# A change to a kernel

A Trainium2 kernel in raw Bass. Each change is traced through the code before it is run; then its result is given, and at the end why.

## The inputs

From the reference program:

~~~python
kernel_name = 'mk_xattn_ffn_d2_seqx_r4_8ca3ec'
~~~

The reference program's inputs, by name, type and shape:

~~~text
x: float32 [64, 128, 256]
ctx_1024: float32 [64, 128, 256]
L0_xattn_Wq: float32 [256, 256]
L0_xattn_bq: float32 [256]
L0_xattn_Wk: float32 [256, 256]
L0_xattn_bk: float32 [256]
L0_xattn_Wv: float32 [256, 256]
L0_xattn_bv: float32 [256]
L0_xattn_Wo: float32 [256, 256]
L0_xattn_bo: float32 [256]
L0_ffn_ln1_w: float32 [256]
L0_ffn_ln1_b: float32 [256]
L0_ffn_ln2_w: float32 [256]
L0_ffn_ln2_b: float32 [256]
L0_ffn_smha_sim: float32 [256, 8]
L0_ffn_smha_gates: float32 [8]
L0_ffn_q_proj: float32 [8, 256, 128]
L0_ffn_k_proj: float32 [8, 256, 128]
L0_ffn_v_proj: float32 [8, 256, 128]
L0_ffn_o_proj: float32 [8, 128, 256]
L0_ffn_moe_sim: float32 [256, 8]
L0_ffn_moe_gates: float32 [8]
L0_ffn_w1: float32 [8, 256, 256]
L0_ffn_w2: float32 [8, 256, 256]
L1_xattn_Wq: float32 [256, 256]
L1_xattn_bq: float32 [256]
L1_xattn_Wk: float32 [256, 256]
L1_xattn_bk: float32 [256]
L1_xattn_Wv: float32 [256, 256]
L1_xattn_bv: float32 [256]
L1_xattn_Wo: float32 [256, 256]
L1_xattn_bo: float32 [256]
L1_ffn_router_w: float32 [8, 256]
L1_ffn_router_b: float32 [8]
L1_ffn_expert_w: float32 [8, 256, 256]
L1_ffn_expert_b: float32 [8, 256]
~~~

## The kernel

This version passes the check below. Parts that the changes do not touch are left out, as marked.

~~~python
from collections import namedtuple
from contextlib import ExitStack
import numpy as np
import concourse.bass as bass
from concourse import mybir
F32 = mybir.dt.float32
F32R = mybir.dt.float32r
BF16 = mybir.dt.bfloat16
U32 = mybir.dt.uint32
I32 = mybir.dt.int32
ALU = mybir.AluOpType
ACT = mybir.ActivationFunctionType
AX = mybir.AxisListType
P = 128
# ... lines 15 to 19 left out
HID = 128
UH = 4
UNITS = H // UH
# ... lines 23 to 32 left out
def wait(eng, sem, value):
    if isinstance(value, int) and value <= 0:
        return
    eng.wait_ge(sem, value)
# ... lines 37 to 43 left out
    def __init__(self, nc, before=None):
        self.nc, self.before = nc, before
# ... lines 46 to 53 left out
def constants():
# ... lines 55 to 85 left out
    return {
        "ident": np.eye(P),
# ... lines 88 to 109 left out
def layouts(a):
# ... lines 111 to 128 left out
    qkv = np.concatenate([a[f"L0_ffn_{n}_proj"] for n in "qkv"], 2)
    columns = {**a, "L1_ffn_router_w": a["L1_ffn_router_w"].T}
    expert_b = a["L1_ffn_expert_b"].reshape(E * C)
    return {
# ... lines 133 to 138 left out
        "weights1": np.concatenate([on_partitions(w) for w in qkv] + [w for w in a["L0_ffn_o_proj"]], 1),
# ... lines 140 to 143 left out
def busy(pe, S, bank, count):
    for _ in range(count):
        pe.matmul(S.bank[bank], S.before16, S.before16.unsqueeze(1).broadcast_to([P, 4, P]), start=True, stop=True)
# ... lines 147 to 183 left out
    sb = lambda name, shape, dt=F32: mem.enter_context(nc.sbuf_tensor(f"route_{name}", shape, dt))
# ... lines 185 to 188 left out
def route_banks(S):
    xT_ps = [S.bank[n].rearrange("p (k t) -> p k t", k=KT) for n in (0, 1)]
    dotsT_ps = [S.bank[n][0:E, 0:2 * P] for n in (6, 3)]
    dots_ps = [S.bank[n][:, 0:2 * GROUP * E].rearrange("p (s e) -> p s e", s=2 * GROUP) for n in (2, 7)]
    return xT_ps, dotsT_ps, dots_ps, S.bank[2][:, 0:E]
# ... lines 194 to 198 left out
def turn_x(pe, S, X, p):
    wait(pe, X.xT_kept, p - 1)
    for k in range(KT):
        for s in range(2):
            last = pe.transpose(route_banks(S)[0][p % 2][:, k, s * P:(s + 1) * P], S.x[:, 2 * p + s, k * P:(k + 1) * P],
                                S.ident[:])
# ... lines 205 to 211 left out
def turn_dots(pe, S, X, p):
# ... lines 213 to 215 left out
    for s in range(2):
        last = pe.transpose(route_banks(S)[2][p // GROUP % 2][:, 2 * (p % GROUP) + s, :],
                            X.dotsT[:, p % 2, s * P:(s + 1) * P], S.ident[0:E, 0:E])
    last.then_inc(X.dots_made, 1)
def keep_x(act, S, X, p):
    act.wait_ge(X.xT_made, p + 1)
    wait(act, X.dotsT_made, p - 1)
    act.activation(X.xT[:, p % 2], route_banks(S)[0][p % 2], ACT.Copy).then_inc(X.xT_kept, 1)
def keep_dots(act, S, X, p):
    act.wait_ge(X.dotsT_made, p + 1)
    wait(act, X.dots_made, p - 1)
    act.activation(X.dotsT[:, p % 2], route_banks(S)[1][p % 2], ACT.Copy).then_inc(X.dotsT_kept, 1)
# ... lines 228 to 244 left out
def attention(nc, S, L, ctx_dram, W, bias, counted, load_next, signals, first, next_norms, next_table, x_dram=None, R=None, X=None):
# ... lines 246 to 251 left out
    with ExitStack() as mem:
        def sb(name, shape, dt=F32):
            return mem.enter_context(nc.sbuf_tensor(f"{L}_{name}", shape, dt))
# ... lines 255 to 264 left out
        probsT = sb("probsT", [P, UNITS, UH, P])
# ... lines 266 to 270 left out
        score_bank = [S.bank[u].rearrange("p (h k) -> p h k", h=UH) for u in range(UNITS)]
        pT_ps = [S.bank[n].rearrange("p (h k) -> p h k", h=UH) for n in (4, 0, 4, 4)]
        o_ps = S.bank[5].rearrange("p (z m q) -> p z m q", z=2, m=KT)
        nT_ps, k_ps = (S.bank[6].rearrange("p (k t) -> p k t", k=KT) for _ in range(2))
        v_ps = S.bank[6].rearrange("p (s c) -> p s c", s=2)
        q_ps = S.bank[7].rearrange("p (k t) -> p k t", k=KT)
        y_ps = S.bank[7].rearrange("p (s c) -> p s c", s=2)
# ... lines 278 to 285 left out
        pT_made, pT_ready, pv_done, o_kept = sem("pT_made"), sem("pT_ready"), sem("pv_done"), sem("o_kept")
# ... lines 287 to 307 left out
        with nc.Block() as block:
# ... lines 309 to 339 left out
            def _(pe):
                def turn_n(p):
                    wait(pe, n_ready, p + 1)
                    wait(pe, v_ready, p)
                    for k in range(KT):
                        for s in range(2):
                            last = pe.transpose(nT_ps[:, k, s * P:(s + 1) * P],
                                                normed[:, s, k * P:(k + 1) * P], S.ident[:])
# ... lines 348 to 382 left out
                def score(p, b, s):
                    for q16, k16, start in ((S.hide_q16, S.hide_k16, True), (S.rest_q16, rest_k16, False)):
                        for u in range(UNITS):
# ... lines 386 to 388 left out
                            if start and u == 0:
                                wait(pe, pT_ready, UP * p + UNITS * (s - 1) + 2)
# ... lines 391 to 403 left out
                def turn_p(p, k):
                    wait(pe, exp_done, UP * p + k + 1)
                    if k % UNITS != 1:
                        wait(pe, pT_ready, UP * p + k - (k % UNITS == 2))
                    for i in range(UH):
                        last = pe.transpose(pT_ps[k % UNITS][:, i, :], probs[:, k % UNITS, i, :], S.ident[:])
                    last.then_inc(pT_made, 1)
                def times_v(p, b, k):
                    s, u = divmod(k, UNITS)
                    m, e = divmod(u, 2)
                    wait(pe, pT_ready, UP * p + k + 1)
# ... lines 415 to 418 left out
                    for i in range(UH):
                        last = pe.matmul(o_ps[32 * i:32 * (i + 1), 0, m, :], v_pad[:, b, s, e, UH * m + i, :],
                                         probsT[:, u, i, :], start=u == 0, stop=True, skip_group_check=True)
                    last.then_inc(pv_done, 1)
                def turn_recip(p, s):
                    pe.wait_ge(recip_spread, 2 * p + s + 1)
                    for m in range(KT):
                        last = pe.transpose(o_ps[:, 1, m, :], recip_wide[:, s, m, :], S.ident[:])
# ... lines 427 to 489 left out
            def _(act):
# ... lines 491 to 503 left out
                def round_n(p):
                    act.wait_ge(tn_ready, p + 1)
                    wait(act, q_made, 2 * p)
                    act.activation(nT[0][:], nT_ps, ACT.Copy).then_inc(nhi_ready, 1)
                def round_c(p, b):
                    act.wait_ge(ctx_loaded[b], 8 * (p - b) + 16)
                    wait(act, v_made, p - 1)
                    act.activation(cT[0][:, b].rearrange("p k t -> p (k t)"), ctx_in[:, b], ACT.Copy
# ... lines 512 to 548 left out
                def round_w(n):
                    hi, _, src = pieces[BY_ORDER[n]]
                    act.activation(hi, src, ACT.Copy).then_inc(whi_ready, 1)
# ... lines 552 to 584 left out
            def _(dve):
# ... lines 586 to 603 left out
                def keep_p(p, k):
                    dve.wait_ge(pT_made, UP * p + k + 1)
                    wait(dve, pv_done, UP * p + k - UNITS + 1)
                    dve.tensor_copy(probsT[:, k % UNITS], pT_ps[k % UNITS]).then_inc(pT_ready, 1)
# ... lines 608 to 611 left out
                def keep_o(p, s):
# ... lines 613 to 616 left out
                    dve.tensor_copy(o_raw[:, s].rearrange("p z c -> p (z c)"), S.bank[5]).then_inc(o_kept, 1)
# ... lines 618 to 734 left out
            def _(pool):
# ... lines 736 to 759 left out
                def normalize(p, s):
                    n = 2 * p + s
                    pool.wait_ge(o_kept, n + 1)
                    wait(pool, y_made, 2 * p)
                    wait(pool, o_ready, n)
                    hi, lo = (t[:, s].rearrange("p k t -> p (k t)") for t in oT)
                    pool.tensor_tensor(o_sb[:], o_raw[:, s, 0, :], o_raw[:, s, 1, :], ALU.mult)
                    pool.tensor_tensor(hi, o_raw[:, s, 0, :], o_raw[:, s, 1, :], ALU.mult).then_inc(o_done, 1)
                    pool.wait_ge(o_done, n + 1)
                    pool.tensor_tensor(lo, o_sb[:], hi.bitcast(F32), ALU.subtract).then_inc(o_ready, 1)
                def step(p, b):
# ... lines 771 to 773 left out
                    if not is_(p, 0):
                        normalize(p - 1, 1)
# ... lines 776 to 778 left out
                    normalize(p, 0)
# ... lines 780 to 796 left out
                normalize(NP - 1, 1)
def measure_gate(dve, chain, G, bank, squared, n):
    dve.wait_ge(squared, n + 1)
    chain.then(dve.tensor_copy(G.norm[:], bank[:, 0:E]))
    chain.then(dve.tensor_tensor(G.norm[:], bank[:, E:2 * E], G.norm[:], ALU.add))
# ... lines 802 to 824 left out
    n = [at]
    def then(ins):
        n[0] += 1
        ins.then_inc(step, 1)
        dve.wait_ge(step, T.steps * index + n[0])
    return then
def gate_before(S, dve, T, G, dots, step, index):
    then = gate_chain(dve, T, step, index, 0)
    each = range(T.n)
    ts, stt = dve.tensor_scalar, dve.scalar_tensor_tensor
    if T.summed:
        for i in each:
            last = stt(T.logit[:, i, :], dots[:, i, :], T.rnorm[:, i:i + 1], G.gates[:], ALU.mult, ALU.subtract)
    else:
        for i in each:
            last = stt(T.partial[:, i, :], dots[:, i, E:2 * E], T.rnorm[:, i:i + 1], G.gates[:], ALU.mult, ALU.subtract)
        then(last)
        for i in each:
            last = stt(T.logit[:, i, :], dots[:, i, 0:E], T.rnorm[:, i:i + 1], T.partial[:, i, :], ALU.mult, ALU.add)
    then(last)
    dve.memset(S.carrier[:, 1:2], 0.0)
    for i in each:
        last = dve.max(T.best[:, i, :], T.logit[:, i, :])
    then(last)
    for i in each:
        second = T.best[:, i, 1:2]
        stt(T.tied[:, i, :], T.logit[:, i, :], second, S.rank[:, i, :], ALU.is_ge, ALU.mult)
        ts(T.above[:, i, :], T.logit[:, i, :], second, 2.0 * E, ALU.is_gt, ALU.mult)
    then(ts(T.none[:], T.best[:, :, 0], 0.0, None, ALU.is_le))
    then(dve.tensor_tensor(T.key[:], T.tied[:], T.above[:], ALU.add))
    dve.memset(S.carrier[:, 1:2], 0.0)
    for i in each:
        last = dve.max(T.order[:, i, :], T.key[:, i, :])
    then(last)
def gate_after(dve, T, out, exp_done, step, index, ready):
    then = gate_chain(dve, T, step, index, T.half)
    each = range(T.n)
    ts = dve.tensor_scalar
    for i in each:
        last = ts(T.active[:, i, :], T.key[:, i, :], T.order[:, i, 1:2], T.none[:, i:i + 1], ALU.is_ge, ALU.mult)
    then(last)
    then(dve.scalar_tensor_tensor(T.active[:], T.logit[:], 0.0, T.active[:], ALU.is_gt, ALU.add))
    dve.wait_ge(exp_done, index + 1)
    then(dve.scalar_tensor_tensor(T.exp[:], T.exp[:], 1.0, T.active[:], ALU.max, ALU.mult))
    then(dve.tensor_reduce(T.total[:], T.exp[:], AX.X, ALU.add))
    then(dve.reciprocal(T.total[:], T.total[:]))
    for i in each:
        last = ts(out[:, i, :], T.exp[:, i, :], T.total[:, i:i + 1], None, ALU.mult)
    last.then_inc(ready, 1)
def parities(eng, count, step, ahead=2, begin=0, unrolled=False):
    if unrolled:
        for n in range(begin, count):
            step(n, n % 2)
        return
    for n in range(begin, ahead):
        step(n, n % 2)
    if count > ahead + 4:
        with eng.Fori(ahead // 2, count // 2 - 2) as i:
            for b in range(2):
                step(2 * i + b, b)
    for n in range(max(ahead, count - 4), count):
        step(n, n % 2)
def mixture_attention(nc, S, L, W, G, ln_w, ln_b, next_ln, hs_dram, load_next, signals):
    NS = S.n_seq
    late, early = slice(NS - 4, NS), slice(0, NS - 2)
    Q3 = 3 * HID
    ORDER = (3, 0, 1, 2, 5, 4, 7, 6)
    with ExitStack() as mem:
        def sb(name, shape, dt=F32):
            return mem.enter_context(nc.sbuf_tensor(f"{L}_{name}", shape, dt))
        sem = lambda name: signals.sem(f"{L}_{name}")
        normed = S.ffn_normed
        square = sb("square", [P, C])
        nT = [sb("nT_hi", [P, 2, KT, P], F32R), sb("nT_lo", [P, 2, KT, P], F32R)]
        T = gate_tiles(sb, 1, True)
        rw = sb("rw", [P, 2, 1, E])
        rw_out = sb("rw_out", [P, 2, E])
        qkv = sb("qkv", [P, 2, Q3])
        qkv_odd = sb("qkv_odd", [P, 2, Q3])
        qkv_part = sb("qkv_part", [P, 3, Q3])
# ... lines 905 to 911 stand in the diff
        out_part = sb("out_part", [P, 3, C])
        nT_ps = S.bank[0][:, 0:C].rearrange("p (k t) -> p k t", k=KT)
# ... lines 914 to 926 stand in the diff
        late_step, late_root, late_ready = sem("late_step"), sem("late_root"), sem("late_ready")
        next_step, next_root = sem("next_step"), sem("next_root")
        BY_POOL = (5, 7, 9)
        hs_stored = [sem("hs_even_stored"), sem("hs_odd_stored")]
        next_loaded_rows, next_normed, next_scaled = sem("next_rows_loaded"), sem("next_normed"), sem("next_scaled")
        def weight_ready(pe, n):
            if n in BY_POOL:
                pe.wait_ge(wlo_by_pool, BY_POOL.index(n) + 1)
            else:
                pe.wait_ge(wlo_ready, n + 1 - sum(m < n for m in BY_POOL))
        has = lambda s, ahead: not any(is_(s, NS - 1 - d) for d in range(ahead))
        with nc.Block() as block:
            @block.sync
            def _(sp):
                signals.clear_before(sp)
                sp.wait_ge(wlo_ready, len(W.pieces) - len(BY_POOL))
                sp.wait_ge(wlo_by_pool, len(BY_POOL))
                next_loaded = load_next(sp)
                def load_first_rows():
                    sp.wait_ge(M.tn_ready, NS)
                    sp.wait_ge(M.squared, NS)
                    for b in range(2):
                        sp.wait_ge(hs_stored[b], 8 * (NS - 2))
                    sp.dma_start(normed[:], hs_dram[0:2].rearrange("s t c -> t s c")).then_inc(next_loaded_rows, 16)
                def step(s, b):
                    if is_(s, NS - 2):
                        load_first_rows()
                    sp.wait_ge(M.o_even_added, 4 * (s + 1))
                    sp.dma_start(hs_dram[bass.ds(s, 1)].rearrange("s t c -> (s t) c"), hs[:, b]
                                 ).then_inc(hs_stored[b], 16)
                parities(sp, NS, step)
                for b in range(2):
                    sp.wait_ge(hs_stored[b], 8 * NS)
                wait(sp, *next_loaded)
            @block.tensor
            def _(pe):
                def turn_n(s, b):
                    pe.wait_ge(M.n_ready, s + 1)
                    wait(pe, M.nlo_ready, s)
                    for k in range(KT):
                        last = pe.transpose(nT_ps[:, k, :], normed[:, b, k * P:(k + 1) * P], S.ident[:])
                    last.then_inc(M.tn_ready, 1)
                def project_first(s, b):
                    pe.wait_ge(M.nlo_ready, s + 1)
                    wait(pe, M.first_read, s)
                    wait(pe, M.gate_step, T.steps * (s - 1) + T.logit_made)
                    for k in range(KT):
                        last = mm3(pe, first_bank, [t[:, b, k, :] for t in nT], [w[1][:, k, :] for w in (W.hi, W.lo)],
                                   k == 0, k == KT - 1)
                    last.then_inc(M.first_made, 1)
                def project(s, b, e):
                    if e % 2 == 0:
                        wait(pe, M.even_added, 4 * s + e // 2)
                    else:
                        wait(pe, M.odd_read, 3 * s + e // 2 - 1)
                    for k in range(KT):
                        last = mm3(pe, q_bank[e % 2], [t[:, b, k, :] for t in nT],
                                   [w[e][:, k, :] for w in (W.hi, W.lo)], k == 0, k == KT - 1)
                    last.then_inc((M.q_even_made, M.q_odd_made)[e % 2], 1)
                def turn_qk(s, b):
                    pe.wait_ge(M.even_added, 4 * (s + 1))
                    wait(pe, M.alo_ready, s)
                    for n in range(2):
                        last = pe.transpose(qkT_ps[:, n, :], qkv[:, b, n * HID:(n + 1) * HID], S.ident[:])
# ... lines 991 to 997 stand in the diff
                    wait(pe, M.pT_ready, s)
# ... lines 999 to 1008 stand in the diff
                    by_dve = n in (0, 3)
                    if by_dve:
                        wait(pe, M.o_even_added, 4 * s + (2 if n else 0))
                    else:
                        wait(pe, M.o_odd_read, 4 * s + 2 * (n - 1))
                    mm3(pe, S.bank[6 if by_dve else 7], [t[:] for t in aT],
                        [w[:, 2 * n:2 * n + 2, :].rearrange("p e c -> p (e c)") for w in (W.o_hi, W.o_lo)],
                        True, True).then_inc(M.o_even_made if by_dve else M.o_odd_made, 1)
                def step(s, b):
                    first, one, two, three = is_(s, 0), has(s, 1), has(s, 2), has(s, 3)
                    for e in range(E):
                        if e == 2:
                            if two:
                                project_first(s + 2, b)
                        elif one:
                            project(s + 1, 1 - b, ORDER[e])
                        if e == 1:
                            turn_qk(s, b)
                        if e == 2:
                            score(s)
                        if e == 4:
# ... lines 1030 to 1037 stand in the diff
                        if e in (0, 2, 3, 5) and not first:
                            project_out(s - 1, {0: 1, 2: 0, 3: 2, 5: 3}[e])
                        if e == E - 1 and three:
                            turn_n(s + 3, 1 - b)
                turn_n(0, 0)
                weight_ready(pe, 1)
                project_first(0, 0)
                turn_n(1, 1)
                for e in range(E):
                    if e == 2:
                        project_first(1, 1)
                    else:
                        weight_ready(pe, 2 + e - (e > 2))
                        project(0, 0, ORDER[e])
                turn_n(2, 0)
                parities(pe, NS, step, 4)
                for n in (1, 0, 2, 3):
                    project_out(NS - 1, n)
            @block.scalar
            def _(act):
                def norm(s, b):
                    wait(act, M.tn_ready, s - 1)
                    act.activation(normed[:, b, :], S.x[:, s, :], ACT.Identity, bias=S.shift2[:, bass.ds(s, 1)],
                                   scale=S.rstd2[:, bass.ds(s, 1)]).then_inc(M.n_made, 1)
                def first_ln(s):
                    wait(act, M.o_even_added, 4 * (s - 1) + 1)
                    act.activation(y[:], S.x[:, s, :], ACT.Identity, bias=S.shift[:, bass.ds(s, 1)],
                                   scale=S.rstd[:, bass.ds(s, 1)]).then_inc(M.y_ready, 1)
                def squares(s, b):
                    act.wait_ge(M.n_ready, s + 1)
                    wait(act, M.guarded, s)
                    act.activation(square[:], normed[:, b, :], ACT.Square, accum_out=T.square_sum[:]).then_inc(M.squared, 1)
                def round_n(s, b):
                    act.wait_ge(M.tn_ready, s + 1)
                    wait(act, M.q_even_made, 4 * (s - 1))
                    act.activation(nT[0][:, b], nT_ps, ACT.Copy).then_inc(M.nhi_ready, 1)
                def gate_exp(s):
                    act.wait_ge(M.gate_step, T.steps * s + T.logit_made)
                    act.activation(T.exp[:], T.logit[:], ACT.Exp).then_inc(M.gate_exp, 1)
                def weigh_odd(s, b, e):
                    if e == 1:
                        act.wait_ge(M.first_made, s + 1)
                        act.wait_ge(M.gate_ready, s + 1)
                        wait(act, M.even_added, 4 * (s - 1))
                        act.activation(qkv_odd[:, b, :], first_bank[:, 0:Q3], ACT.Copy, scale=rw[:, b, 0, e:e + 1]
                                       ).then_inc(M.first_read, 1)
                    else:
                        act.wait_ge(M.q_odd_made, 3 * s + e // 2)
                        wait(act, M.odd_added, 3 * (s - 1) + {3: 2, 5: 1, 7: 3}[e])
                        act.activation(qkv_part[:, e // 2 - 1, :], q_bank[1], ACT.Copy, scale=rw[:, b, 0, e:e + 1]
                                       ).then_inc(M.odd_read, 1)
                def keep_qk(s):
                    act.wait_ge(M.turned, s + 1)
                    wait(act, M.scored, s)
                    act.activation(qkT[:, 0, :], qkT_ps[:, 0, :], ACT.Copy, scale=-float(HID) ** -0.5)
                    act.activation(qkT[:, 1, :], qkT_ps[:, 1, :], ACT.Copy).then_inc(M.qkT_ready, 1)
                def exps(s):
                    act.wait_ge(M.max_ready, s + 1)
                    wait(act, M.pT_made, s)
                    wait(act, M.recip_done, s)
                    act.activation(probs[:], masked[:], ACT.Exp, bias=neg_max[:], scale=-1.0, accum_out=row_sum[:]).then_inc(M.exp_done, 1)
                def keep_p(s):
                    act.wait_ge(M.pT_made, s + 1)
# ... lines 1101 to 1107 stand in the diff
                    act.wait_ge(M.o_odd_made, 2 * s + n)
                    for i in range(2):
                        at = 2 * (n - 1) + i
                        if at == 0:
                            act.wait_ge(M.kept, s + 1)
                            wait(act, M.o_even_added, 4 * (s - 1) + 3)
                            out = hs_odd[:]
                        else:
                            wait(act, M.o_odd_added, 4 * (s - 1) + (1, 3, 4)[at - 1])
# ... lines 1117 to 1131 stand in the diff
                        weigh_odd(s + 1, 1 - b, 1)
                        weigh_odd(s + 1, 1 - b, 3)
                    if not first:
                        weigh_out(s - 1, 1 - b, 1)
                    keep_qk(s)
                    exps(s)
                    if two:
                        gate_exp(s + 2)
                    if not first:
                        weigh_out(s - 1, 1 - b, 2)
                    if one:
                        weigh_odd(s + 1, 1 - b, 5)
                    keep_p(s)
                    if three:
                        squares(s + 3, 1 - b)
                    if one:
                        weigh_odd(s + 1, 1 - b, 7)
                    round_a(s)
                    first_ln(s)
                    if is_(s, 3):
                        act.wait_ge(late_ready, 1)
                def round_w(n):
                    hi, _, src = W.pieces[n]
                    act.activation(hi, src, ACT.Copy).then_inc(whi_ready, 1)
                norm(0, 0)
                round_w(0)
                round_w(1)
                norm(1, 1)
                round_n(0, 0)
                squares(0, 0)
                for n in range(2, 5):
                    round_w(n)
                round_n(1, 1)
                gate_exp(0)
                squares(1, 1)
                for n in range(5, 8):
                    round_w(n)
                weigh_odd(0, 0, 1)
                weigh_odd(0, 0, 3)
                round_w(8)
                gate_exp(1)
                norm(2, 0)
                weigh_odd(0, 0, 5)
                weigh_odd(0, 0, 7)
                squares(2, 0)
                for n in range(9, 11):
                    round_w(n)
                parities(act, NS, step, 4, unrolled=True)
                weigh_out(NS - 1, 1, 1)
                act.wait_ge(next_step, VAR_STEPS)
                act.activation(S.root[:, early], S.var[:, early], ACT.Sqrt).then_inc(next_root, 1)
                weigh_out(NS - 1, 1, 2)
                act.activation(S.warm[:], S.one, ACT.Gelu)
            @block.vector
            def _(dve):
                def rest_n(s, b):
                    dve.wait_ge(M.nhi_ready, s + 1)
                    dve.tensor_tensor(nT[1][:, b], nT_ps, nT[0][:, b].bitcast(F32), ALU.subtract).then_inc(M.nlo_ready, 1)
                def guard(s):
                    dve.wait_ge(M.squared, s + 1)
                    wait(dve, M.rooted, s)
                    dve.tensor_scalar(T.squared[:], T.square_sum[:], 1e-24, None, ALU.max).then_inc(M.guarded, 1)
                def gate_first(s):
                    dve.wait_ge(M.first_made, s + 1)
                    dve.wait_ge(M.rooted, s + 1)
                    gate_before(S, dve, T, G, dots_ps.unsqueeze(1), M.gate_step, s)
                def gate_last(s, b):
                    wait(dve, M.odd_read, 3 * (s - 1))
                    wait(dve, M.kept, s - 1)
                    gate_after(dve, T, rw[:, b], M.gate_exp, M.gate_step, s, M.gate_ready)
                def weigh_even(s, b, e):
                    n = 4 * s + e // 2
                    dve.wait_ge(M.q_even_made, n + 1)
                    wait(dve, M.even_added, n)
                    if e == 0:
                        dve.wait_ge(M.gate_ready, s + 1)
                        dve.wait_ge(M.first_read, s + 1)
                        wait(dve, M.attn_made, s - 1)
                    if e == E - 2:
                        dve.wait_ge(M.odd_added, 3 * (s + 1))
                    dve.scalar_tensor_tensor(qkv[:, b, :], q_bank[0], rw[:, b, 0, e:e + 1],
                                             (qkv_odd if e in (0, E - 2) else qkv)[:, b, :], ALU.mult, ALU.add
                                             ).then_inc(M.even_added, 1)
                def row_max(s):
                    dve.wait_ge(M.scored, s + 1)
                    wait(dve, M.exp_done, s)
                    dve.memset(S.carrier[:, 0:1], 0.0)
                    dve.tensor_tensor_reduce(masked[:], scores, S.hidden[:], 1.0, LARGEST, ALU.add, ALU.min, neg_max[:]
                                             ).then_inc(M.max_ready, 1)
# ... lines 1221 to 1231 stand in the diff
                def weigh_out(s, b, n):
                    dve.wait_ge(M.o_even_made, 2 * s + (2 if n else 1))
                    for i in range(2):
                        at = 4 * s + (2 if n else 0) + i
                        wait(dve, M.o_even_added, at)
                        if n == 0 and i == 0:
                            dve.wait_ge(M.y_ready, s + 1)
                            dve.wait_ge(M.kept, s + 1)
                        if n == 3 and i == 0:
                            dve.wait_ge(M.o_odd_added, 4 * (s + 1))
                        if n == 3 and i == 1:
                            wait(dve, M.x_added, s - 1)
                            wait(dve, hs_stored[b], 8 * (s - b))
                        out = hs[:, b, :] if n and i else hs_even[:]
                        term = hs_even if i else hs_odd if n else y
                        dve.scalar_tensor_tensor(out, o_bank[0][:, i, :], rw_out[:, b, 2 * n + i:2 * n + i + 1],
                                                 term[:], ALU.mult, ALU.add).then_inc(M.o_even_added, 1)
                def stats(s, b):
                    dve.wait_ge(M.o_even_added, 4 * (s + 1))
                    dve.bn_stats(S.stats[:, s, :], hs[:, b, :])
                def step(s, b):
                    first, one, two, three = is_(s, 0), has(s, 1), has(s, 2), has(s, 3)
                    if two:
                        rest_n(s + 2, b)
                    if one:
                        weigh_even(s + 1, 1 - b, 0)
                    row_max(s)
                    if two:
                        gate_first(s + 2)
                    if not first:
# ... lines 1262 to 1273 stand in the diff
                    if three:
                        guard(s + 3)
                    rest_a(s)
                    if one:
                        weigh_even(s + 1, 1 - b, 6)
                    if isinstance(s, int) and s < 4:
                        late_norms(s)
                def affine_first():
                    dve.wait_ge(M.n_made, 1)
                    dve.tensor_tensor(normed[:, 0, :], normed[:, 0, :], ln_w[:], ALU.mult).then_inc(M.scaled, 1)
                    dve.wait_ge(M.scaled, 1)
                    dve.tensor_tensor(normed[:, 0, :], normed[:, 0, :], ln_b[:], ALU.add).then_inc(M.n_ready, 1)
                def norm_next():
                    dve.wait_ge(next_loaded_rows, 16)
                    for n in range(2):
                        dve.tensor_scalar(normed[:, n, :], normed[:, n, :], S.mean[:, n:n + 1], S.rstd[:, n:n + 1],
                                          ALU.subtract, ALU.mult).then_inc(next_normed, 1)
                def affine_next():
                    w, b = (t[:].unsqueeze(1).broadcast_to([P, 2, C]) for t in next_ln)
                    dve.wait_ge(next_normed, 2)
                    dve.tensor_tensor(normed[:], normed[:], w, ALU.mult).then_inc(next_scaled, 1)
                    dve.wait_ge(next_scaled, 1)
                    dve.tensor_tensor(normed[:], normed[:], b, ALU.add).then_inc(next_scaled, 1)
                    dve.wait_ge(next_scaled, 2)
                def rest_w(n):
                    hi, lo, src = W.pieces[n]
                    dve.wait_ge(whi_ready, n + 1)
                    dve.tensor_tensor(lo, src, hi.bitcast(F32), ALU.subtract).then_inc(wlo_ready, 1)
                late_chain = Norm(dve, late_step)
                def late_norms(s):
                    if s == 0:
                        mean_steps(late_chain, S, late)
                    if s == 1:
                        var_steps(late_chain, S, late)
                    if s == 2:
                        dve.wait_ge(late_root, 1)
                        second_steps(late_chain, S, late)
                    if s == 3:
                        dve.wait_ge(late_root, 2)
                        late_chain.then(dve.tensor_tensor(S.rstd2[:, late], S.root[:, late], S.rstd[:, late], ALU.mult))
                        shift_by(dve, S, late, S.shift, S.rstd)
                        shift_by(dve, S, late, S.shift2, S.rstd2).then_inc(late_ready, 1)
                affine_first()
                rest_w(0)
                rest_w(1)
                rest_n(0, 0)
                guard(0)
                rest_w(2)
                rest_w(3)
                gate_first(0)
                rest_n(1, 1)
                guard(1)
                gate_last(0, 0)
                rest_w(4)
                weigh_even(0, 0, 0)
                gate_first(1)
                rest_w(6)
                gate_last(1, 1)
                weigh_even(0, 0, 2)
                rest_w(8)
                weigh_even(0, 0, 4)
                weigh_even(0, 0, 6)
                guard(2)
                rest_w(10)
                parities(dve, NS, step, 4, unrolled=True)
                dve.wait_ge(M.y_ready, NS)
                chain = Norm(dve, next_step)
                mean_steps(chain, S, early)
                var_steps(chain, S, early)
                weigh_out(NS - 1, 1, 0)
                dve.wait_ge(next_root, 1)
                chain.then(dve.reciprocal(S.rstd[:, early], S.root[:, early]))
                norm_next()
                weigh_out(NS - 1, 1, 3)
                stats(NS - 1, 1)
                affine_next()
            @block.gpsimd
            def _(pool):
                def root(s):
                    pool.wait_ge(M.guarded, s + 1)
# ... lines 1354 to 1360 left out
                def add_odd(s, b, n):
# ... lines 1362 to 1365 left out
                    elif n == 1:
                        pool.wait_ge(M.even_added, 4 * s + 3)
                        out, left, right = qkv_odd[:, b, :], qkv_part[:, 0, :], qkv[:, b, :]
# ... lines 1369 to 1372 left out
                def add_out(s, n):
                    wait(pool, M.o_odd_added, 4 * s + n)
                    if n == 1:
                        pool.wait_ge(M.o_even_added, 4 * s + 2)
                    else:
                        pool.wait_ge(M.o_odd_read, 4 * s + (2, 0, 3, 4)[n])
                    term = (out_part[:, 0, :], hs_even[:], out_part[:, 1, :], out_part[:, 2, :])[n]
                    pool.tensor_tensor(hs_odd[:], hs_odd[:], term, ALU.add).then_inc(M.o_odd_added, 1)
                def add_hs(s, b):
                    pool.wait_ge(M.o_even_added, 4 * (s + 1))
# ... lines 1383 to 1426 left out
def mixture_mlp(nc, S, L, W, G, ln_w, ln_b, hs_dram, load_next, signals):
# ... lines 1428 to 1431 left out
    with ExitStack() as mem:
        def sb(name, shape, dt=F32):
            return mem.enter_context(nc.sbuf_tensor(f"{L}_{name}", shape, dt))
        sem = lambda name: signals.sem(f"{L}_{name}")
        normed = S.ffn_normed
        square = S.bank[7].rearrange("p (s c) -> p s c", s=2)
        nT = [sb("nT_hi", [P, 2, KT, 2 * P], F32R), sb("nT_lo", [P, 2, KT, 2 * P], F32R)]
        T = gate_tiles(sb, 2, False)
        rw = sb("rw", [P, 2, 2, E])
# ... lines 1441 to 1446 left out
        nT_ps = S.bank[0].rearrange("p (k t) -> p k t", k=KT)
        dots_ps = S.bank[1][:, 0:4 * E].rearrange("p (s e) -> p s e", s=2)
        up_bank = [S.bank[2], S.bank[3]]
        dotsT_ps = S.bank[6][0:2 * E, 0:2 * P]
        down_bank = [S.bank[4], S.bank[5]]
        names = ("n_made scaled n_ready squared guarded rooted tn_ready nhi_ready nlo_ready dotsT_made dotsT_kept dots_made gate_step gate_exp "
                 "gate_ready up_made inter_ready ihi_ready ilo_ready down_made added stats_done").split()
        M = named(**{n: sem(n) for n in names})
# ... lines 1455 to 1465 left out
        with nc.Block() as block:
# ... lines 1467 to 1482 left out
            def _(pe):
                def turn_n(p):
                    wait(pe, M.n_ready, p)
                    wait(pe, M.nlo_ready, p)
                    for k in range(KT):
                        for s in range(2):
                            last = pe.transpose(nT_ps[:, k, s * P:(s + 1) * P], normed[:, s, k * P:(k + 1) * P], S.ident[:])
# ... lines 1490 to 1500 left out
                def turn_dots():
                    for s in range(2):
                        last = pe.transpose(dots_ps[:, s, :], dotsT[:, s * P:(s + 1) * P], S.ident[0:2 * E, 0:2 * E])
# ... lines 1504 to 1552 left out
            def _(act):
                def round_n(p, b):
                    act.wait_ge(M.tn_ready, p + 1)
                    wait(act, M.up_made, E * (p - 1))
                    act.activation(nT[0][:, b], nT_ps, ACT.Copy).then_inc(M.nhi_ready, 1)
# ... lines 1558 to 1563 left out
                def keep_dots(p):
                    act.wait_ge(M.dotsT_made, p + 1)
                    wait(act, M.dots_made, p)
                    act.activation(dotsT[:], dotsT_ps, ACT.Copy).then_inc(M.dotsT_kept, 1)
# ... lines 1568 to 1587 left out
                def round_w(n):
                    hi, _, src = W.pieces[n]
                    act.activation(hi, src, ACT.Copy).then_inc(whi_ready, 1)
# ... lines 1591 to 1604 left out
            def _(dve):
# ... lines 1606 to 1625 left out
                def gate_last(p, b):
                    gate_after(dve, T, rw[:, b], M.gate_exp, M.gate_step, p, M.gate_ready)
# ... lines 1628 to 1633 left out
                def add(p, b, e):
                    n = E * p + e
                    dve.wait_ge(M.down_made, n + 1)
                    if e == 0:
                        dve.wait_ge(M.gate_ready, p + 1)
                    wait(dve, M.added, 2 * n)
                    out = down_bank[e % 2].rearrange("p (s c) -> p s c", s=2)
                    for s in range(2):
                        dve.scalar_tensor_tensor(total[:, b, s, :], out[:, s, :], rw[:, b, s, e:e + 1],
# ... lines 1643 to 1743 left out
def routed_experts(nc, S, L, W, R, X, bias_dram, out_dram, signals):
# ... lines 1745 to 1754 left out
    with ExitStack() as mem:
        def sb(name, shape, dt=F32):
            return mem.enter_context(nc.sbuf_tensor(f"{L}_{name}", shape, dt))
# ... lines 1758 to 1780 left out
        place_ps = [S.bank[4 + n][:, 0:GS * E].rearrange("p (s e) -> p s e", s=GS) for n in range(2)]
        count_ps = S.bank[6][:, 0:E]
        mT_ps = [S.bank[n][:, 0:KT * P].rearrange("p (k t) -> p k t", k=KT) for n in (0, 1, 5)]
        y_ps = [S.bank[2 + n][:, 0:C] for n in range(NT)]
        spare = S.bank[7]
# ... lines 1786 to 1788 left out
        M = named(**{n: sem(n) for n in names})
# ... lines 1790 to 1792 left out
        with nc.Block() as block:
# ... lines 1794 to 1815 left out
            def _(pe):
# ... lines 1817 to 1850 left out
                def turn_m(t):
                    pe.wait_ge(M.m_ready, t + 1)
                    wait(pe, M.mlo_ready, t - NT + 1)
                    for k in range(KT):
                        last = pe.transpose(mT_ps[t % NT][:, k, :], m_normed[:, t % NT, k * P:(k + 1) * P], S.ident[:])
# ... lines 1856 to 1880 left out
            def _(act):
                def round_w(e):
                    act.activation(W.hi[:, :, e, :], W.raw[:, e], ACT.Copy).then_inc(M.whi_ready, 1)
# ... lines 1884 to 1905 left out
                def round_m(t):
                    act.wait_ge(M.mT_made, t + 1)
                    wait(act, M.y_made, t - NT + 1)
                    act.activation(mT[0][:, t % NT], mT_ps[t % NT], ACT.Copy).then_inc(M.mhi_ready, 1)
# ... lines 1910 to 1916 left out
            def _(dve):
# ... lines 1918 to 2000 left out
                def split_bias():
                    dve.wait_ge(M.bias_loaded, 16)
                    dve.scalar_tensor_tensor(minus_two[:], S.ident[:, 0:1].broadcast_to([P, P]), -1.0,
                                             S.ident[:, 1:2].broadcast_to([P, P]), ALU.mult, ALU.subtract).then_inc(M.bias_rounded, 1)
                    dve.tensor_copy(bias_hi, bias_row).then_inc(M.bias_rounded, 1)
                    dve.wait_ge(M.bias_rounded, 2)
                    dve.scalar_tensor_tensor(bias[:].rearrange("p e c -> p (e c)"), bias_hi.bitcast(F32), S.ident[:, 1:2],
# ... lines 2008 to 2066 left out
def setup(nc, S, a, gates, R):
    loaded, columns_loaded, gates_loaded = S.sem("setup_loaded"), S.sem("columns_loaded"), S.sem("gates_loaded")
    S.weights_loaded, S.rows_loaded = S.sem("weights0_loaded"), S.sem("rows_loaded")
    S.x_loaded = [S.sem(f"x{n}_loaded") for n in range(S.n_seq // CHUNK)]
    S.x_measured = S.sem("x_measured")
# ... lines 2072 to 2075 left out
    S.load_rows = lambda dma: dma.dma_start(*rows(FIRST_ROWS, sum(w for _, w in ROWS))).then_inc(S.rows_loaded, 16)
# ... lines 2077 to 2084 left out
    S.finish_gates = finish_gates
    with nc.sbuf_tensor("setup_ones", [P, P], F32) as ones, nc.Block() as block:
# ... lines 2087 to 2105 left out
        def _(pe):
            for n, G in enumerate(gates):
                pe.wait_ge(worked, n + 2)
                pe.matmul(S.bank[n][:, 0:KT * E], ones[:], G.work[:].rearrange("p k e -> p (k e)"),
                          start=True, stop=True).then_inc(squared, 1)
        @block.vector
        def _(dve):
# ... lines 2113 to 2117 left out
            for n, G in enumerate(gates):
                measure_gate(dve, chain, G, S.bank[n], squared, n)
# ... lines 2120 to 2132 left out
def program(nc, a, out):
    with ExitStack() as mem:
        def sb(name, shape, dt=F32):
            return mem.enter_context(nc.sbuf_tensor(name, shape, dt))
        S = Named()
        S.n_seq = a["x"].shape[0]
        S.sem = lambda name: mem.enter_context(nc.semaphore(name))
        S.bank = [mem.enter_context(nc.psum_tensor(f"bank{n}", [P, 512], F32))[:] for n in range(8)]
        S.rows = sb("x_all", [P, S.n_seq, ROW])
        S.x = S.rows[:, :, 0:C]
        S.stats = sb("stats", [P, S.n_seq, 6])
        S.mean, S.var, S.root = (sb(n, [P, S.n_seq]) for n in ("mean", "var", "root"))
        S.rstd, S.rstd2 = sb("rstd", [P, S.n_seq]), sb("rstd2", [P, S.n_seq])
        S.shift, S.shift2 = S.var, S.root
        S.raw = sb("raw_weights", [P, 2 * E * KT * C])
        S.ffn_normed = sb("ffn_normed", [P, 2, C])
        S.carrier, S.warm = sb("carrier", [P, 2]), sb("warm", [P, 1])
# ... lines 2150 to 2154 left out
        S.constants = sb("constants", [P, sum(widths)])
        c = dict(zip(shapes, parts(S.constants, widths)))
        S.ident, S.hidden, S.head_half, S.minus_half = c["ident"], c["hidden"], c["head_half"], c["minus_half"]
        S.one = c["one"]
        S.hide_q16, S.hide_k16, S.rest_q16, S.rest_k16, S.rest_count_k16, S.before16 = (
            c[n].bitcast(BF16) for n in ("hide_q", "hide_k", "rest_q", "rest_k", "rest_count_k", "before"))
        S.region, S.token, S.tiles = c["region"], c["token"], c["tiles"]
        S.rank, S.euler = (c[n].rearrange("p (s e) -> p s e", e=E) for n in ("rank", "euler"))
        S.row_tile = sb("rows", [P, sum(w for _, w in ROWS)])
        row = dict(zip([n for n, _ in ROWS], parts(S.row_tile, [w for _, w in ROWS])))
        S.columns = sb("columns", [P, KT * sum(w for _, w in COLUMNS)])
# ... lines 2166 to 2177 left out
        def weights(own, name, shape):
            return [own.enter_context(nc.sbuf_tensor(f"{name}_{part}", shape, F32R)) for part in ("hi", "lo")]
# ... lines 2180 to 2192 left out
        with ExitStack() as own:
            W = Named()
            Q3 = 3 * HID
            flat = weights(own, "W1", [P, E * KT * Q3 + KT * E])
            ends = np.cumsum([KT * (Q3 + (E if e == 1 else 0)) for e in range(E)])
            W.hi, W.lo = ([t[:, int(end) - KT * width:int(end)].rearrange("p (k w) -> p k w", k=KT)
                           for end, width in zip(ends, [Q3 + (E if e == 1 else 0) for e in range(E)])] for t in flat)
            W.o_hi, W.o_lo = weights(own, "W1_o", [P, E, C])
            raw = S.raw[:, 0:E * KT * 3 * HID].rearrange("p (e k w) -> p e k w", e=E, k=KT)
            raw_o = S.raw[:, E * KT * 3 * HID:].rearrange("p (e c) -> p e c", e=E)
            gate_columns = [t[1][:, :, Q3:] for t in (W.hi, W.lo)]
            W.pieces = ([(*gate_columns, attention_gate.sim)]
                        + [(W.hi[e][:, :, 0:Q3], W.lo[e][:, :, 0:Q3], raw[:, e]) for e in (1, 3, 0, 2, 5, 4, 7, 6)]
# ... lines 2206 to 2244 left out
~~~

## The check

Each version is built for the chip and then run in the instruction-level simulator with its race detector on. The run must end, and the outputs must be finite and agree with the reference within bounds. A version can fail by a data race, a semaphore race, a deadlock, NaN or inf, wrong values, a read of memory that it has not written, or a refusal by the build. The simulator fills memory that was never written with NaN and refuses most reads of bytes that still belong to an earlier tile.

## Change 1, to the kernel above

~~~diff
--- before.py
+++ after.py
@@ -905,7 +905,6 @@
         qkT = sb("qkT", [P, 2, P])
         neg_max, row_sum, row_scale = sb("neg_max", [P, 1]), sb("row_sum", [P, 1]), sb("row_scale", [P, 1])
         masked, probs, probsT = sb("masked", [P, P]), sb("probs", [P, P]), sb("probsT", [P, P])
-        attn = sb("attn", [P, HID])
         aT = [sb("aT_hi", [P, P], F32R), sb("aT_lo", [P, P], F32R)]
         y = sb("y", [P, C])
         hs_even, hs_odd, hs = sb("hs_even", [P, C]), sb("hs_odd", [P, C]), sb("hs", [P, 2, C])
@@ -914,13 +913,13 @@
         first_bank, dots_ps = S.bank[3][:, 0:Q3 + E], S.bank[3][:, Q3:Q3 + E]
         qkT_ps = S.bank[1][:, 0:2 * P].rearrange("p (k t) -> p k t", k=2)
         aT_ps = S.bank[1][:, 0:P]
-        scores, attn_ps, pT_ps = S.bank[2][:, 0:P], S.bank[2][:, 0:HID], S.bank[2][:, P:2 * P]
+        scores, pT_ps = S.bank[2][:, 0:P], S.bank[2][:, P:2 * P]
         q_bank = [S.bank[4][:, 0:Q3], S.bank[5][:, 0:Q3]]
         o_bank = [S.bank[6].rearrange("p (e c) -> p e c", e=2), S.bank[7].rearrange("p (e c) -> p e c", e=2)]
         names = ("n_made scaled n_ready squared guarded rooted tn_ready nhi_ready nlo_ready first_made first_read "
                  "gate_step gate_exp gate_ready kept q_even_made q_odd_made even_added odd_read odd_added "
                  "turned qkT_ready scored max_ready exp_done recip_done pT_made pT_ready attn_made "
-                 "attn_ready aT_made ahi_ready alo_ready o_even_made o_odd_made o_even_added o_odd_read "
+                 "ahi_ready alo_ready o_even_made o_odd_made o_even_added o_odd_read "
                  "o_odd_added y_ready x_added").split()
         M = named(**{n: sem(n) for n in names})
         whi_ready, wlo_ready, wlo_by_pool = sem("whi_ready"), sem("wlo_ready"), sem("wlo_by_pool")
@@ -991,7 +990,7 @@
                     last.then_inc(M.turned, 1)
                 def score(s):
                     pe.wait_ge(M.qkT_ready, s + 1)
-                    wait(pe, M.attn_ready, s)
+                    wait(pe, M.pT_ready, s)
                     pe.matmul(scores, qkT[:, 0, :], qkT[:, 1, :], start=True, stop=True).then_inc(M.scored, 1)
                 def turn_p(s):
                     pe.wait_ge(M.exp_done, s + 1)
@@ -999,10 +998,7 @@
                     pe.transpose(pT_ps, probs[:], S.ident[:]).then_inc(M.pT_made, 1)
                 def times_v(s, b):
                     pe.wait_ge(M.pT_ready, s + 1)
-                    pe.matmul(attn_ps, probsT[:], qkv[:, b, 2 * HID:Q3], start=True, stop=True).then_inc(M.attn_made, 1)
-                def turn_a(s):
-                    pe.wait_ge(M.attn_ready, s + 1)
-                    pe.transpose(aT_ps, attn[:], S.ident[:]).then_inc(M.aT_made, 1)
+                    pe.matmul(aT_ps, qkv[:, b, 2 * HID:Q3], probsT[:], start=True, stop=True).then_inc(M.attn_made, 1)
                 def project_out(s, n):
                     if n == 1:
                         pe.wait_ge(M.alo_ready, s + 1)
@@ -1030,8 +1026,6 @@
                             turn_p(s)
                         if e == 5:
                             times_v(s, b)
-                        if e == 6:
-                            turn_a(s)
                         if is_(s, 1) and e == 0:
                             weight_ready(pe, E + 1)
                             weight_ready(pe, E + 2)
@@ -1101,7 +1095,7 @@
                     wait(act, M.attn_made, s)
                     act.activation(probsT[:], pT_ps, ACT.Copy).then_inc(M.pT_ready, 1)
                 def round_a(s):
-                    act.wait_ge(M.aT_made, s + 1)
+                    act.wait_ge(M.attn_made, s + 1)
                     wait(act, M.o_odd_made, 2 * s)
                     act.activation(aT[0][:], aT_ps, ACT.Copy).then_inc(M.ahi_ready, 1)
                 def weigh_out(s, b, n):
@@ -1117,15 +1111,10 @@
                             out = out_part[:, at - 1, :]
                         act.activation(out, o_bank[1][:, i, :], ACT.Copy, scale=rw_out[:, b, 2 * n + i:2 * n + i + 1]
                                        ).then_inc(M.o_odd_read, 1)
-                def keep_gate(s, b):
-                    act.wait_ge(M.gate_ready, s + 1)
-                    wait(act, M.o_even_added, 4 * (s - 1))
-                    act.activation(rw_out[:, b, :], rw[:, b, 0, :], ACT.Copy).then_inc(M.kept, 1)
                 def step(s, b):
                     first, one, two, three = is_(s, 0), has(s, 1), has(s, 2), has(s, 3)
                     if two:
                         round_n(s + 2, b)
-                    keep_gate(s, b)
                     if three:
                         norm(s + 3, 1 - b)
                     if one:
@@ -1221,11 +1210,12 @@
                 def sum_scale(s):
                     dve.wait_ge(M.exp_done, s + 1)
                     dve.reciprocal(row_scale[:], row_sum[:]).then_inc(M.recip_done, 1)
-                def normalize(s):
-                    dve.wait_ge(M.attn_made, s + 1)
+                def scale_gate(s, b):
                     dve.wait_ge(M.recip_done, s + 1)
-                    wait(dve, M.aT_made, s)
-                    dve.tensor_scalar(attn[:], attn_ps, row_scale[:], None, ALU.mult).then_inc(M.attn_ready, 1)
+                    dve.wait_ge(M.gate_ready, s + 1)
+                    wait(dve, M.o_even_added, 4 * (s - 1))
+                    wait(dve, M.o_odd_read, 4 * (s - 1))
+                    dve.tensor_scalar(rw_out[:, b, :], rw[:, b, 0, :], row_scale[:], None, ALU.mult).then_inc(M.kept, 1)
                 def rest_a(s):
                     dve.wait_ge(M.ahi_ready, s + 1)
                     dve.tensor_tensor(aT[1][:], aT_ps, aT[0][:].bitcast(F32), ALU.subtract).then_inc(M.alo_ready, 1)
@@ -1262,12 +1252,12 @@
                         weigh_out(s - 1, 1 - b, 0)
                     if one:
                         weigh_even(s + 1, 1 - b, 2)
+                    sum_scale(s)
+                    scale_gate(s, b)
                     if two:
                         gate_last(s + 2, b)
-                    sum_scale(s)
                     if one:
                         weigh_even(s + 1, 1 - b, 4)
-                    normalize(s)
                     if not first:
                         weigh_out(s - 1, 1 - b, 3)
                         stats(s - 1, 1 - b)
~~~

### Trace

1. The hunks in order.
 - Buffers: `attn` [P, HID] is removed.
 - Banks: `attn_ps` (bank 2, columns 0:128) is removed. `scores` and `pT_ps` stay in bank 2; `aT_ps` stays in bank 1, on columns 0:128, which `qkT_ps` also uses.
 - Semaphores: `attn_ready` and `aT_made` are removed.
 - PE `score`: its wait changes from `attn_ready` to `pT_ready`.
 - PE `times_v`: it now writes `aT_ps` directly, with v as the stationary operand and `probsT` moving. `turn_a` and its call at e == 6 are removed.
 - ACT `round_a`: it waits on `attn_made`, no longer on `aT_made`. `keep_gate` is removed.
 - DVE: `normalize` is removed. `scale_gate` writes `rw_out` and increments `kept`; `sum_scale` moves ahead of `gate_last`.

2. Algebra of `pe.matmul(aT_ps, qkv[:, b, 2 * HID:Q3], probsT[:], ...)`. A matmul gives lhsT.T @ rhs. With v as [keys, HID] and `probsT` as [keys, queries], the result is [HID, queries], the transpose of probs·v. Both operands are fp32 in SBUF, 128 by 128, and the output uses 512 bytes of one bank. The row scale 1/sum now multiplies `rw_out`, one value per query partition. The output terms multiply by `rw_out` on those same partitions, while `y` is added unscaled. The value is right, since the projection is linear.

3. Bank 2: can `score(s)` overwrite something still being read? `pT_ready >= s` means `keep_p(s-1)` has finished reading `pT_ps`. The DVE read of `scores` for s-1 ended before `max_ready`, then `exp_done`, `pT_made` and `pT_ready`. `turn_p(s)` writes the bank only after `exp_done`, hence after `row_max(s)`. Both accesses have a chain of waits.

4. Bank 1: `times_v(s)` waits on `pT_ready >= s+1`, which follows `qkT_ready` through `score`, `row_max`, `exps` and `turn_p`. So ACT has finished with `qkT_ps`. The previous `aT_ps` was read by `rest_a(s-1)`, and `turn_qk(s)` waited on `alo_ready >= s` earlier on PE. The next `turn_qk(s+1)` waits on `alo_ready >= s+1`. Bank 1 is ordered.

5. `scale_gate`: `row_scale` comes from `reciprocal` on the same engine, with `dve.wait_ge(M.recip_done, s + 1)` between. `rw` is guarded by `gate_ready >= s+1`. The old readers of `rw_out[:, b]`, from trip s-2, are covered by `o_even_added >= 4*(s-1)` on DVE and `o_odd_read >= 4*(s-1)` on ACT. The next writer of `rw[:, b]`, `gate_last(s+2, b)`, comes after it and waits on `kept >= s+1`. Readers of the new `rw_out` wait on `kept`: DVE at n == 0, i == 0 and ACT at at == 0. For s = 0 the last two waits of `scale_gate` have values of at most 0 and vanish.

6. Deadlock: `sum_scale(s)` on DVE now blocks before `gate_last(s+2)` until `exps(s)`. `exps(s)` needs `max_ready`, which comes from the earlier `row_max(s)`. ACT's preceding `weigh_odd(s+1, 1)` needs `gate_ready >= s+2`, given by `gate_last(s+1)` in DVE trip s-1 or the prologue. `weigh_out(s-1, 1)` needs `kept >= s`, given in trip s-1. The `o_odd_read >= 4*(s-1)` wait is met by ACT's work for s-2, done during its trip s-1. No cycle appears in these lines.

7. `aT`, whose readers on PE are the four `project_out` calls. Before the change `round_a` waited on `aT_made`, which came from PE at e == 6. Now it waits on `attn_made` from e == 5. What else lay between on PE? In a PE step the order at e == 5 is:
 `if e == 5: times_v(s, b)`
 and, below it, `if e in (0, 2, 3, 5) and not first: project_out(s - 1, {0: 1, 2: 0, 3: 2, 5: 3}[e])`.
 So `project_out(s-1, 3)`, which reads `aT` of s-1, is issued after `times_v(s)`. Its completion is no longer implied by the semaphore that `round_a(s)` waits on. The old `turn_a`, at e == 6, came after it, and the Trainium skill's page on TensorE says that matmuls start and complete in program order, so `aT_made` did imply it.

8. Does the other wait in `round_a` close this? `wait(act, M.o_odd_made, 2 * s)` counts n = 1 and n = 2 only, since n = 0 and 3 increment `o_even_made`. The 2s-th increment is n = 2 of s-1, issued at e == 3. It says nothing about n = 3.

9. Does ACT's own order close it? Just before `round_a(s)` stands `if one: weigh_odd(s + 1, 1 - b, 7)`, which waits on `q_odd_made >= 3*(s+1)+3`. That count is reached by `project(s+1, ..., 7)`, and `ORDER[6]` is 7, so PE issues it at e == 6, after `project_out(s-1, 3)`. For a middle trip, such as s = 2, the wait is 12 and covers the read. For s = 0 there is no `project_out(s-1)`. So all trips with `one` true are covered.

10. Last trip, s = NS-1: `has(s, 1)` is false, so `weigh_odd(s+1, ..., 7)` is absent. What remains on ACT:
 - `weigh_out(NS-2, 0, 1)` and `weigh_out(NS-2, 0, 2)`, whose highest wait on `o_odd_made` is 2(NS-2)+2, PE's e == 3.
 - `keep_qk`, `exps` and `keep_p`, whose waits concern PE work up to e == 4, or DVE work that precedes the result of n = 3.
 - `round_a`, with `attn_made >= NS` and `o_odd_made >= 2(NS-1)`.
 None of these follows `project_out(NS-2, 3)`.

11. Could DVE supply the edge? `weigh_out(s-1, 1-b, 3)` does wait on `o_even_made >= 2(s-1)+2`, before `rest_a(s)`. That protects the `aT[1]` write, but ACT waits on nothing DVE does after it. `aT[0]` is written by `act.activation(aT[0][:], aT_ps, ACT.Copy)`.

12. The overlap: once `times_v(NS-1)` completes, ACT is released to overwrite all of `aT[0]`. PE is meanwhile at `project_out(NS-2, 3)`, first waiting on `o_even_added >= 4(NS-2)+2`, then passing `[t[:] for t in aT]` to `mm3`. Its body is left out, but its operands are these tiles. Nothing orders the write with that read.

13. The remaining place is `qkv[:, b]` reuse: `weigh_even` with e == 0 still waits on `attn_made`, which `times_v` still increments. That place is ordered.

14. Weighing: the values, banks, new scale and waits on `kept` hold. The fault is the write-after-read on `aT[0]` in the last trip, hidden elsewhere by the wait for project 7. It is unordered on every schedule, so the race detector should report it before wrong values are compared. The forecast is a data race.

Verdict before the run: it fails with a data race (chance of passing: 6 in 100).

### Result

The version failed with a data race.

~~~text
RaceCondition: Single-core race (core 0)
WRITE(M1_aT_hi) without proper synchronization with prior op READ(M1_aT_hi) which is PE instruction #9662, but this WRITE is only synchronized with PE instructions through #9659.
Prior Instruction I-10235 :  PE Matmult out=[dt.float32@bank6_set:[[512, 128], [1, 512]]] in=[dt.float32r@W1_o_lo_set+1536:[[2048, 128], [1, 512]], dt.float32r@M1_aT_hi_set:[[128, 128], [1, 128]]] start_tensor_calc=False stop_tensor_calc=True tile_size=(128, 128) tile_position=(0, 0)  update:S[M1_o_even_made]++1
Current Instruction I-13433 : ACT Activation wait:S[M1_o_odd_made]>=126 out=[dt.float32r@M1_aT_hi_set:[[128, 128], [1, 128]]] in=[dt.float32@bank1_set:[[512, 128], [1, 128]], 0, 1, 0] func=ActivationFunctionType.Copy  update:S[M1_ahi_ready]++1
~~~

## Trying a fix

Step 12 found this fault. The ACT write of `M1_aT_hi` waits for `M1_o_odd_made` >= 126, so s = 63, the last trip. The PE read, #9662, uses `W1_o_lo` at offset 1536 = 6 * 256, hence n = 3. ACT is synchronized only through #9659. `round_a(s)` must wait for `o_even_made` to reach 2*s, the increment of `project_out(s - 1, 3)`.

~~~diff
--- before.py
+++ after.py
@@ -1098,4 +1098,5 @@
                     act.wait_ge(M.attn_made, s + 1)
                     wait(act, M.o_odd_made, 2 * s)
+                    wait(act, M.o_even_made, 2 * s)
                     act.activation(aT[0][:], aT_ps, ACT.Copy).then_inc(M.ahi_ready, 1)
                 def weigh_out(s, b, n):
~~~

The 2*s-th increment of `o_even_made` is that of n = 3 for s-1, so the wait orders every earlier read of `aT[0]` before the write. That product needs only `o_even_added` >= 4*(s-1)+2, from `weigh_out(s - 1, 1 - b, 0)`, which DVE reaches before `sum_scale(s)` and without `round_a(s)`; no cycle appears. Later increments come from the same PE queue. `aT[1]`, `rw_out` and banks 1 and 2 recount as ordered. The residual risk is a second fault hidden in left-out lines. Chance of passing: 91 in 100.

The patched version passed the check.

The pass confirms that waiting for n = 3 of trip s-1 orders the write of `aT[0]`; the patched version was not run on a chip. It cures the fault and keeps the whole change. In trips with `one` true the wait on project 7 already gave this order; in the last trip `round_a` gives up its overlap with `project_out(s - 1, 3)`. The feared second fault in left-out lines did not show in this check.

## Why change 1 failed

The deciding rule, from the message and the Trainium skill's architecture page, is that engines run in parallel and synchronize with each other only through semaphores. Before the change, `turn_a` stood behind `project_out(s - 1, 3)` in PE's queue, so `aT_made` carried the order. A chip can be harmed: `project_out` may still wait on `o_even_added` when ACT overwrites `aT[0]` (not run).

The trace in hindsight. The forecast was right. Steps 7 to 10 decided it, and they hold: `times_v` precedes `project_out(s-1, 3)` on PE, the odd count omits n = 3, and the wait on project 7 hides the gap except in the last trip. Recounted: `ORDER[6]` is 7, 3*(2+1)+3 is 12, and 2(NS-1) is 126 with NS = 64. Step 12 rested on the left-out body of `mm3`; the message confirms that it reads `aT_hi`. The patched version, which differs only by the added wait, settles in the simulator the doubts on the scale, `kept`, deadlock and bank reuse.

To carry over. When a producer stage is removed and a consumer's wait moves to an earlier increment on the same engine, list the reads and writes issued between the two increments that touch what the consumer, or the work behind it, uses. Check each against the remaining waits, in the last trip too, where conditional work that carried an order may be absent.
